# A change to a kernel

A Trainium2 kernel in raw Bass. Each change is traced through the code before it is run; then its result is given, and at the end why.

## The inputs

From the reference program:

~~~python
kernel_name = 'mk_gnn_ffn_d1_gnn_r32_b3fc09'
~~~

The reference program's inputs, by name, type and shape:

~~~text
x: float32 [10000, 768]
src: int32 [10000]
dst: int32 [10000]
L0_gnn_W_fc: float32 [64, 64]
L0_gnn_attn_l: float32 [12, 64]
L0_gnn_attn_r: float32 [12, 64]
L0_gnn_W_res: float32 [64, 64]
L0_ffn_slots: float32 [64, 768]
L0_ffn_scale: float32 [64]
L0_ffn_fc1_weight: float32 [64, 768, 96]
L0_ffn_fc1_bias: float32 [64, 96]
L0_ffn_fc2_weight: float32 [64, 96, 768]
L0_ffn_fc2_bias: float32 [64, 768]
L0_ffn_norm_weight: float32 [768]
~~~

## The kernel

This version passes the check below. Parts that the changes do not touch are left out, as marked.

~~~python
import concourse.bass as bass
from concourse import mybir
from concourse.alu_op_type import AluOpType as ALU
from contextlib import ExitStack
F32 = mybir.dt.float32
BF16 = mybir.dt.bfloat16
I32 = mybir.dt.int32
ACT = mybir.ActivationFunctionType
AX = mybir.AxisListType
P = 128
LAP = 6
# ... lines 12 to 19 stand in the diff
    def ring(self, depth):
        return self.slot % depth
    def div(self, depth):
        return self.lap * (LAP // depth) + self.slot // depth
    def after(self, depth):
        return not isinstance(self.t, int) or self.t >= depth
    def shift(self, by):
        over = (self.slot + by) // LAP
        return Step(self.t + by, self.lap + over, (self.slot + by) % LAP, P)
def ring_uses(tiles, depth, slot):
    return (tiles - slot + depth - 1) // depth
def walk(eng, full, unroll, tail_rows, body):
    for t in range(unroll):
        body(Step(t, 0, t, P))
    with eng.Fori(1, full // unroll) as lap:
        for k in range(unroll):
            body(Step(lap * unroll + k, lap, k, P))
    if tail_rows:
        body(Step(full, full // unroll, 0, tail_rows))
def build(nc, x, src, dst, w_cat, w_fc, attn, slots, scale, w1, b1t, w2, b2, norm_w, out):
    N, D = x.shape
    H, DH = attn.shape[1] // 2, w_fc.shape[0]
    S, _, F = w1.shape
    FULL, TAIL = N // P, N % P
    NT = FULL + 1
    C = D // P
    ET = 80
    EG = 4
    GROUPS = ET // EG
# ... lines 49 to 58 stand in the diff
    x1_dram = nc.dram_tensor("x1_dram", (N, D), F32).ap()
    ctx = ExitStack()
    with ctx:
        def sb(name, shape, dt=F32):
            return ctx.enter_context(nc.sbuf_tensor(name, shape, dt))
# ... lines 64 to 71 stand in the diff
        logits = sb("logits", [P, NT, S])
        src_i = sb("src_i", [P, ET], I32)
        dst_i = sb("dst_i", [P, ET], I32)
# ... lines 75 to 86 left out
        def scratch(name, shape, dt=F32):
            return ph.enter_context(nc.sbuf_tensor(name, shape, dt))
# ... lines 89 to 98 left out
        dst_ti = scratch("dst_ti", [P, ET], I32)
        hi_i = scratch("hi_i", [P, ET], I32)
# ... lines 101 to 106 stand in the diff
        scale_sb = scratch("scale_sb", [S, 1])
        s_norm = scratch("s_norm", [S, 4])
        xa = scratch("xa", [P, 6, D])
        ha = scratch("ha", [P, 2, D])
        haT = scratch("haT", [P, 2, D])
# ... lines 112 to 115 left out
        XR = 2 * EG
# ... lines 117 to 123 stand in the diff
        lk = scratch("lk", [P, EG, H])
# ... lines 125 to 127 left out
        smax = scratch("smax", [EG * H, P])
# ... lines 129 to 139 stand in the diff
        zo = scratch("zo", [P, 4, ROW])
# ... lines 141 to 144 left out
        rr = scratch("rr", [ET, ROW])
        ff = scratch("ff", [ET, ROW])
# ... lines 147 to 149 left out
        bwT = scratch("bwT", [ET, H, ET])
# ... lines 151 to 156 left out
        ph = ExitStack()
# ... lines 158 to 165 stand in the diff
        uT = scratch("uT", [P, D])
# ... lines 167 to 200 left out
        ps = ctx.enter_context(nc.psum_tensor("ps", [P, 8 * 512], F32))
        def bank(b, n=512, at=0):
            return ps[:, b * 512 + at:b * 512 + at + n]
        def sems(names):
            return [sem(n) for n in names.split()]
        s_in, s_edge_in, s_edge_pad, s_dstp, s_ident, s_pool = sems("s_in s_edge_in s_edge_pad s_dstp s_ident s_pool")
# ... lines 207 to 229 stand in the diff
            "g_init g_lt g_max g_new g_neg g_exp g_c g_cd g_back g_pg g_y g_l g_ym g_ya")
        f_in, f_d, f_p, f_a, f_h, f_y = sems("f_in f_d f_p f_a f_h f_y")
        f_w1 = [sem(f"f_w1_{i}") for i in range(4)]
        f_w2 = [sem(f"f_w2_{i}") for i in range(4)]
# ... lines 234 to 239 stand in the diff
            n = [start]
            def link(ins):
                n[0] += 1
                ins.then_inc(s, 1)
                eng.wait_ge(s, n[0])
# ... lines 245 to 247 left out
        def _(sp):
            sp.wait_ge(s_edge_pad, 2)
# ... lines 250 to 252 left out
                             lst[E_FULL * P:].rearrange("(a p) -> a p", a=1)).then_inc(s_edge_in, 16)
# ... lines 254 to 260 stand in the diff
            sp.wait_ge(s_edge_in, 64)
            sp.dma_start(dst_padded[:, :], e_dst[:, :]).then_inc(s_dstp, 16)
            def load_x(st):
# ... lines 264 to 272 stand in the diff
                             .rearrange("k p -> (k p)").partition_broadcast(P)).then_inc(e_row[gb], 16)
            def rows_out(lap, k):
                t = lap * XR + k
# ... lines 276 to 278 left out
                sp.dma_start(seg_rows[bass.ds(t * P, P), :], zo[:, k % 4, :]).then_inc(e_out[k % 4], 16)
# ... lines 280 to 323 left out
            def store_out(st):
                sp.wait_ge(o_o, st.t + 1)
                sp.dma_start(out[tile_rows(st), :], oo[0:st.rows, st.ring(3), :]).then_inc(o_out[st.ring(3)], 16)
            walk(sp, FULL, NU, TAIL, store_out)
            for i in range(3):
                sp.wait_ge(o_out[i], 16 * ring_uses(NT, 3, i))
        @block.gpsimd
# ... lines 331 to 336 stand in the diff
            g.memset(ones[:, :], 1.0).then_inc(s_pool, 1)
# ... lines 338 to 340 left out
            g.memset(table[:, :, :], 0.0).then_inc(s_pool, 1)
# ... lines 342 to 351 left out
            def rstd(st):
                b = st.ring(2)
                g.wait_ge(a_mv, st.t + 1)
                g.tensor_tensor(mva[:, b, 2:3], mva[:, b, 1:2], kc[:, 1:2], ALU.add).then_inc(a_ve, 1)
                g.wait_ge(a_ve, st.t + 1)
                g.tensor_tensor(mva[:, b, 3:4], mva[:, b, 2:3], kc[:, 0:1], ALU.pow).then_inc(a_rstd, 1)
# ... lines 358 to 401 stand in the diff
                                 in_offset=bass.IndirectOffsetOnAxis(ap=first_end[:, 0:1], axis=0)).then_inc(b_ff, 16)
            g.wait_ge(b_dve, 22)
            g.wait_ge(b_in, 16)
            g.indirect_dma_start(out=seg_rows[:, :], in_=ff[:, :], in_offset=None,
                                 out_offset=bass.IndirectOffsetOnAxis(ap=first_end[:, 0:1], axis=0)).then_inc(b_fix, 16)
            g.wait_ge(b_fix, 16)
# ... lines 408 to 423 stand in the diff
                u, r, s6 = st.t, st.ring(3), st.slot
                base = u * 6
                g.wait_ge(n_mv, u + 1)
                g.tensor_tensor(pw[:, 0:1], mvn[:, r, 1:2], kc[:, 2:3], ALU.mult).then_inc(n_pw, 1)
                g.wait_ge(n_pw, base + 1)
                g.tensor_tensor(pw[:, 1:2], pw[:, 0:1], kc[:, 3:4], ALU.add).then_inc(n_pw, 1)
# ... lines 430 to 457 left out
            for i in range(3):
                g.wait_ge(n_st[i], 16 * ring_uses(NT, 3, i))
            def load_x1(st):
# ... lines 461 to 463 left out
                g.dma_start(xo[0:st.rows, st.slot, :], x1_dram[tile_rows(st), :]).then_inc(o_x[st.slot], 16)
            walk(g, FULL, NU, TAIL, load_x1)
# ... lines 466 to 472 stand in the diff
            for i, m in enumerate((e_srcf, e_dstf, e_flag)):
                last = tr(bank(7, ET, i * ET), m[:, :], ident[0:ET, 0:ET])
            last.then_inc(s_pe, 1)
            pe.wait_ge(s_dve, 6)
# ... lines 477 to 479 left out
            pe.wait_ge(s_dve, 16)
# ... lines 481 to 495 stand in the diff
                pe.wait_ge(a_hh, st.t + 1)
                if st.after(2):
                    pe.wait_ge(a_ev, st.t - 1)
                for c in range(C):
                    last = tr(bank(2 * b, P, c * P), ha[:, b, c * P:(c + 1) * P], ident[:, :])
                last.then_inc(a_tr, 1)
# ... lines 502 to 506 left out
            def group(lap, gb, first):
# ... lines 508 to 520 left out
                for j in range(EG):
                    last = mm(ps[0:ET, 6 * 512:6 * 512 + P], hot_hi[:, gb, j, :], hot_lo[:, gb, j, :],
# ... lines 523 to 554 left out
            HH = H // 2
            for i in range(2):
                last = mm(ps[0:ET, i * 512:i * 512 + HH * ET], ones[0:ET, 0:ET],
                          bd[:, i * HH:(i + 1) * HH, :].rearrange("j h k -> j (h k)"), start=True, stop=True)
            last.then_inc(b_pe, 1)
            pe.wait_ge(b_act, 1)
            for h in range(H):
                at = (2 + h // HH) * 512 + (h % HH) * ET
                last = tr(ps[0:ET, at:at + ET], be[:, h, :], ident[0:ET, 0:ET])
# ... lines 564 to 579 stand in the diff
                if st.after(1):
                    pe.wait_ge(n_L, st.t)
                for c in range(C):
                    last = mm(bank(5, S), uT[:, c * P:(c + 1) * P], slT[:, c, :], start=(c == 0), stop=(c == C - 1))
                last.then_inc(n_lg, 1)
            def group_transpose(q, tiles, rows, first):
# ... lines 586 to 590 left out
                for j in range(tiles):
                    last = tr(ps[0:S, 6 * 512 + j * P:6 * 512 + j * P + rows], lg[0:rows, j, :],
# ... lines 593 to 602 left out
            def group_inputs(q, tiles, rows, s0, first):
# ... lines 604 to 606 left out
                for c in range(C):
                    for j in range(tiles):
                        last = mm(bank(7, S, c * S), uu[0:rows, s0 + j, c:D:C], pg[0:rows, j, :],
                                  start=(j == 0), stop=(j == tiles - 1))
                last.then_inc(g_y, 1)
# ... lines 612 to 635 stand in the diff
                last.then_inc(n_t3, 1)
                if k == 0 and st.after(3):
                    group_transpose(st.div(3) - 1, NG, P, isinstance(st.t, int) and st.t < 6)
# ... lines 639 to 645 stand in the diff
            group_back(QL - 1, NG, P)
            group_inputs(QL - 1, NG, P, NG, False)
            group_transpose(QL, 1, TAIL, False)
# ... lines 649 to 651 left out
            mm(bank(5, S), ones[0:S, :], cdiag[:, :], start=True, stop=True).then_inc(f_p, 1)
            pe.wait_ge(f_d, 3)
            def first_products(lap):
                for q in range(4):
                    pe.wait_ge(f_w1[q], 16 * (lap + 1))
                    for e in range(2):
                        s = lap * 8 + 2 * q + e
                        for c in range(C):
                            last = mm(ps[0:F, bass.ds(s, 1)], w1b[:, q, e, c * F:(c + 1) * F],
                                      yT[:, c, bass.ds(s, 1)], start=(c == 0), stop=(c == C - 1))
                    last.then_inc(f_h, 1)
            def second_products(lap):
                for q in range(4):
                    pe.wait_ge(f_w2[q], 16 * (lap + 1))
                    for e in range(2):
                        s = lap * 8 + 2 * q + e
                        for c in range(C):
                            last = mm(ps[:, bass.ds(512 + c * S + s, 1)], w2b[:, q, e, c * P:(c + 1) * P],
# ... lines 670 to 679 left out
            for c in range(C):
                last = tr(ps[0:S, 2 * 512 + c * P:2 * 512 + (c + 1) * P], y2T[:, c * S:(c + 1) * S], ident[:, :])
# ... lines 682 to 689 left out
            def out_step(st):
# ... lines 691 to 695 left out
                tr(ps[0:S, (4 + b) * 512:(4 + b) * 512 + P], ex[:, b, :], ident[:, :]).then_inc(o_t, 1)
# ... lines 697 to 699 left out
            walk(pe, FULL, NU, TAIL, out_step)
            mix(Step(FULL, FULL // NU, 0, P))
        @block.scalar
# ... lines 703 to 714 stand in the diff
                if st.after(2):
# ... lines 716 to 722 stand in the diff
                    table_out(st.t - 1 - NU, NU, P)
            act.wait_ge(s_pool, POOL_SET)
# ... lines 725 to 731 stand in the diff
            table_out(FULL, 1, TAIL)
            def group(lap, gb, first):
# ... lines 734 to 737 left out
                copy(flagT[:, 0:P], ps[0:EG * H, 4 * 512 + P:4 * 512 + 2 * P]).then_inc(e_flag_ev, 1)
# ... lines 739 to 743 left out
                for j in range(EG):
# ... lines 745 to 747 left out
                    copy(zo[:, j, D + H:ROW], eem[:, gb, 1, j, :]).then_inc(e_mcp, 1)
# ... lines 749 to 753 left out
            act.wait_ge(b_dve, 12)
# ... lines 755 to 765 stand in the diff
                act.wait_ge(g_neg, q + 1)
                if not first:
# ... lines 768 to 770 left out
                nc.scalar.activation(dT[:, 0:cols], ps[0:S, 6 * 512:6 * 512 + cols], ACT.Exp, bias=nneg[:, :],
                                     accum_out=dsum[:, :]).then_inc(g_exp, 1)
                nc.scalar.activation(cc[:, :], mrun[:, 1 - par, :], ACT.Exp, bias=nneg[:, :]).then_inc(g_c, 1)
# ... lines 774 to 780 stand in the diff
                nc.scalar.activation(usq[:, :], uu[:, st.slot, :], ACT.Square, accum_out=usum[:, r, :]).then_inc(n_sq, 1)
# ... lines 782 to 785 left out
                copy(uT[:, :], bank(0, D)).then_inc(n_ev3, 1)
                if st.after(1):
                    keep(st.shift(-1))
# ... lines 789 to 795 stand in the diff
            QL = FULL // NG
            group_exp(QL - 1, (QL - 1) % 2, NG * P, False)
            group_exp(QL, QL % 2, TAIL, False)
# ... lines 799 to 821 left out
        def _(dve):
            v = nc.vector
# ... lines 824 to 830 stand in the diff
            dve.wait_ge(s_copies, 2)
            link(v.tensor_scalar(e_flag[:, 1:P], e_eq[:, 1:P], -BIG, None, ALU.mult))
            dve.wait_ge(s_ident, 2)
            dve.wait_ge(s_pe, 2)
            v.tensor_copy(src_i[:, :], bank(7, ET)).then_inc(s_copies, 1)
            v.tensor_copy(flag_t[:, :], bank(7, ET, 2 * ET)).then_inc(s_copies, 1)
            v.tensor_scalar(dst_i[:, :], bank(7, ET, ET), float(N - 1), None, ALU.min).then_inc(s_copies, 1)
            v.tensor_copy(dst_ti[:, :], bank(7, ET, ET)).then_inc(s_copies, 1)
# ... lines 839 to 857 left out
            link(v.tensor_tensor(chain[:, :], chain[:, :], e_eq[:, 0:ET], ALU.mult))
            link(v.tensor_scalar(chain[:, :], chain[:, :], -1.0, BIG, ALU.add, ALU.mult))
            for half in range(2):
# ... lines 861 to 870 stand in the diff
            link(v.tensor_copy(slT[:, :, :].rearrange("p c s -> p (c s)"), bank(7, C * S)))
            def normalise(st):
                b = st.ring(2)
                dve.wait_ge(a_rstd, st.t + 1)
                if st.after(2):
                    dve.wait_ge(a_tr, st.t - 1)
                v.tensor_scalar(ha[:, b, :], xa[:, st.slot, :], mva[:, b, 0:1], mva[:, b, 3:4], ALU.subtract, ALU.mult)\
                    .then_inc(a_hh, 1)
                v.tensor_copy(table[:, bass.ds(st.t, 1), MEAN:RSTD + 1], mva[:, b, 0:4:3]).then_inc(a_mr, 1)
            def stats_step(st):
# ... lines 881 to 883 left out
                v.bn_stats(bna[:, b, 6:12], xa[:, st.slot, 512:D]).then_inc(a_bn, 1)
                dve.wait_ge(a_bn, st.t + 1)
                if st.after(2):
                    dve.wait_ge(a_mr, st.t - 1)
                if st.after(1):
                    normalise(st.shift(-1))
                v.bn_aggr(mva[:, b, 0:2], bna[:, b, :]).then_inc(a_mv, 1)
# ... lines 891 to 904 stand in the diff
                                iota_f[:, :].unsqueeze(1).broadcast_to([P, EG, P]), ALU.is_equal)
                v.tensor_tensor(hot_hi[:, gb, :, :], hi_f[:, bass.ds(t0, EG)].unsqueeze(2).broadcast_to([P, EG, ET]),
                                iota_f[:, 0:ET].unsqueeze(1).broadcast_to([P, EG, ET]), ALU.is_equal).then_inc(e_hot, 1)
                dve.wait_ge(e_sc, n + 1)
                v.scalar_tensor_tensor(lk[:, :, :], sc[:, :, :], SLOPE, sc[:, :, :], ALU.mult, ALU.max).then_inc(e_lk, 1)
# ... lines 910 to 917 left out
                v.tensor_tensor_scan(smax[:, ::-1], flagT[:, P:0:-1], pmax[:, ::-1], -BIG,
                                     ALU.add, ALU.max).then_inc(e_sm, 1)
                dve.wait_ge(e_hist, n + 1)
                v.tensor_tensor(deg[:, :], deg[:, :], ps[0:ET, 6 * 512:6 * 512 + P], ALU.add).then_inc(e_deg, 1)
                dve.wait_ge(e_sm, n + 1)
                v.tensor_tensor(dif[:, :], ps[0:EG * H, 4 * 512:4 * 512 + P], smax[:, :], ALU.subtract).then_inc(e_dif, 1)
                if not early:
# ... lines 925 to 948 stand in the diff
                    v.reciprocal(rl[:, b, :], bank(2 * b + 1, H, D - 512)).then_inc(e_rl, 1)
                    if not first:
# ... lines 951 to 957 stand in the diff
                rows(1)
                sums(0)
                rows(2)
# ... lines 961 to 984 left out
            HH = H // 2
# ... lines 986 to 1003 left out
            link(v.tensor_tensor(bcf[:, :], bcf[:, :], ff[:, LC:LC + H], ALU.mult))
            dve.wait_ge(b_pe, 5)
# ... lines 1006 to 1012 stand in the diff
                                 btot[:, :].unsqueeze(2).broadcast_to([ET, H, DH]), ALU.mult))
            link(v.tensor_tensor(fz, fz, bzv, ALU.add))
# ... lines 1015 to 1019 left out
            def hh(st):
                r = st.ring(3)
                dve.wait_ge(n_x[r], 16 * st.div(3) + 16)
# ... lines 1023 to 1036 stand in the diff
                dve.wait_ge(n_tok, st.t + 1)
                if st.after(3):
                    dve.wait_ge(g_lt, st.div(3))
                    dve.wait_ge(n_keep, st.t - 2)
                v.tensor_scalar(lg[:, r, :], bank(5, S), tok[:, r, :], None, ALU.mult).then_inc(n_L, 1)
# ... lines 1042 to 1061 left out
            def group_sum(q):
# ... lines 1063 to 1066 left out
                v.tensor_tensor(yT[:, :, :].rearrange("p c s -> p (c s)"), ytmp[:, :, :].rearrange("p c s -> p (c s)"),
                                bank(7, C * S), ALU.add).then_inc(g_ya, 1)
            def node_step(st):
                r, k = st.ring(3), st.slot % NG
                tail = isinstance(st.t, int) and st.t == FULL
                if not tail:
                    hh(st.shift(1))
# ... lines 1074 to 1080 stand in the diff
                dve.wait_ge(n_bn, st.t + 1)
                if st.after(1):
                    logits_of(st.shift(-1))
                v.bn_aggr(mvn[:, r, :], bnn[:, :]).then_inc(n_mv, 1)
                if k == 2 and st.after(5):
                    group_scale(st.div(3) - 1, isinstance(st.t, int) and st.t < 6)
                if st.after(6):
                    dve.wait_ge(g_y, st.div(3) - 1)
# ... lines 1089 to 1096 stand in the diff
                    group_max(st.div(3) - 1, (st.slot // NG + 1) % 2, NG * P)
# ... lines 1098 to 1104 stand in the diff
            group_max(QL - 1, (QL - 1) % 2, NG * P)
            group_scale(QL - 1, False)
# ... lines 1107 to 1168 left out
~~~

## The check

Each version is built for the chip and then run in the instruction-level simulator with its race detector on. The run must end, and the outputs must be finite and agree with the reference within bounds. A version can fail by a data race, a semaphore race, a deadlock, NaN or inf, wrong values, a read of memory that it has not written, or a refusal by the build. The simulator fills memory that was never written with NaN and refuses most reads of bytes that still belong to an earlier tile. The race detector takes semaphore waits and drains, with what follows from them, as order. Queue order serves between TensorE's matmuls and transposes, except in the row-tile case below; on another engine it does not order a compute instruction's write after an earlier compute instruction's read, whatever the distance. It also counts as data races, when nothing orders them, two engines on one PSUM bank and 32-partition quadrant, reads included; two matmuls from different row tiles of one tiling mode into one bank and quadrant; and two Pool instructions in which different Q7 cores both read or both write the same 16 partitions, the cores being counted from each operand's start partition. A wait on an engine's compute instruction covers its earlier compute instructions. Most reads of SBUF or PSUM bytes last written under another tensor's name are refused, padding included.

## Change 1, to the kernel above

~~~diff
--- before.py
+++ after.py
@@ -12,8 +12,8 @@
 BIG = 1.0e38
 EPS = 1e-5
 SLOPE = 0.2
-TAB = 32
-A2, MEAN, RSTD = 12, 24, 25
+TAB = 16
+MEAN, RSTD = 12, 13
 class Step:
     def __init__(self, t, lap, slot, rows):
         self.t, self.lap, self.slot, self.rows = t, lap, slot, rows
@@ -49,10 +49,14 @@
     PAD_NODE = ET * P - 1
     ROW = D + 2 * H
     NU = LAP
+    FC = 2 * DH + 4
+    A1C, A2C = 2 * DH, 2 * DH + 2
+    WIDE = C * FC
     POOL_SET = 10
     NG = 3
     LAPS_E = ET // (2 * EG)
     E_FULL, E_TAIL = src.shape[0] // P, src.shape[0] % P
+    node_rows = nc.dram_tensor("node_rows", (N, WIDE), F32).ap()
     node_table = nc.dram_tensor("node_table", (N, TAB), F32).ap()
     seg_rows = nc.dram_tensor("seg_rows", (ET * P, ROW), F32).ap()
     dst_padded = nc.dram_tensor("dst_padded", (ET, P), I32).ap()
@@ -64,8 +68,8 @@
         def sem(name):
             return ctx.enter_context(nc.semaphore(name))
         ident = sb("ident", [P, P])
-        wcat = sb("wcat", [P, DH])
-        avec = sb("avec", [P, C * 2 * H])
+        wres = sb("wres", [P, P])
+        wfc = sb("wfc", [P, C, FC])
         slT = sb("slT", [P, C, S])
         wn = sb("wn", [P, D])
         table = sb("table", [P, NT + 1, TAB])
@@ -101,6 +105,8 @@
         lo_i = scratch("lo_i", [P, ET], I32)
         iota_i = scratch("iota_i", [P, P], I32)
         wfc2 = scratch("wfc2", [DH, 2 * DH])
+        wfcT = scratch("wfcT", [P, DH])
+        frow = scratch("frow", [P, 3, WIDE])
         attn_sb = scratch("attn_sb", [DH, 2 * H])
         slots_sb = scratch("slots_sb", [S, D])
         slots_sq = scratch("slots_sq", [S, D])
@@ -117,7 +123,6 @@
         dst_row = scratch("dst_row", [P, 2, EG * P], I32)
         ix_s = scratch("ix_s", [P, 2, EG], I32)
         ix_d = scratch("ix_d", [P, 2, EG], I32)
-        tg_s = scratch("tg_s", [P, 2, EG, TAB])
         tg_d = scratch("tg_d", [P, 2, EG, TAB])
         dsc = scratch("dsc", [P, 2, EG])
         sc = scratch("sc", [P, EG, H])
@@ -129,11 +134,10 @@
         dif = scratch("dif", [EG * H, P])
         eeT = scratch("eeT", [EG * H, P])
         eem = scratch("eem", [P, 2, 2, EG, H])
-        wt = scratch("wt", [P, 2, EG, H])
         hot_hi = scratch("hot_hi", [P, 2, EG, ET], BF16)
         hot_lo = scratch("hot_lo", [P, 2, EG, P], BF16)
         deg = scratch("deg", [ET, P])
-        xg = scratch("xg", [P, XR, D])
+        xg = scratch("xg", [P, XR, WIDE])
         vv = scratch("vv", [P, 2, D])
         same = scratch("same", [P, 2, P])
         rl = scratch("rl", [P, 2, H])
@@ -158,8 +162,10 @@
         xn = scratch("xn", [P, 3, D])
         ixn = scratch("ixn", [P, 3, 1], I32)
         mr = scratch("mr", [P, 3, 2])
-        cat = scratch("cat", [P, 3, D + ROW])
-        catT = scratch("catT", [P, H * P])
+        hn = scratch("hn", [P, 3, D])
+        hnT = scratch("hnT", [P, D])
+        agg = scratch("agg", [P, 3, ROW])
+        gat = scratch("gat", [P, D])
         x1 = scratch("x1", [P, 3, D])
         uu = scratch("uu", [P, NU, D])
         usq = scratch("usq", [P, D])
@@ -207,23 +213,24 @@
         s_dve, s_pe, s_gp = sems("s_dve s_pe s_gp")
         s_copies, s_sq, s_slots = sems("s_copies s_sq s_slots")
         xa_in = [sem(f"xa_in_{i}") for i in range(6)]
-        a_bn, a_mv, a_ve, a_rstd, a_hh, a_mr, a_tr, a_ev, a_att, a_tab, a_out = sems(
-            "a_bn a_mv a_ve a_rstd a_hh a_mr a_tr a_ev a_att a_tab a_out")
+        a_bn, a_mv, a_ve, a_rstd, a_hh, a_mr, a_tr, a_ev, a_att, a_row, a_tab, a_out = sems(
+            "a_bn a_mv a_ve a_rstd a_hh a_mr a_tr a_ev a_att a_row a_tab a_out")
+        a_st = [sem(f"a_st_{i}") for i in range(3)]
         e_row = [sem(f"e_row_{i}") for i in range(2)]
         e_tab = [sem(f"e_tab_{i}") for i in range(2)]
         e_x = [sem(f"e_x_{i}") for i in range(XR)]
         e_out = [sem(f"e_out_{i}") for i in range(4)]
         e_ix, e_sc, e_lk, e_fb, e_dsc, e_tr, e_flag_ev, e_pm, e_sm, e_dif = sems(
             "e_ix e_sc e_lk e_fb e_dsc e_tr e_flag_ev e_pm e_sm e_dif")
-        e_exp, e_back, e_em, e_wt, e_hot, e_hist, e_deg, e_init = sems(
-            "e_exp e_back e_em e_wt e_hot e_hist e_deg e_init")
+        e_exp, e_back, e_em, e_hot, e_hist, e_deg, e_init = sems(
+            "e_exp e_back e_em e_hot e_hist e_deg e_init")
         e_vv, e_same, e_mm, e_rl, e_z, e_lcp, e_mcp, e_go = sems("e_vv e_same e_mm e_rl e_z e_lcp e_mcp e_go")
         b_in, b_ff, b_fix, b_dve, b_pe, b_act = sems("b_in b_ff b_fix b_dve b_pe b_act")
         n_x = [sem(f"n_x_{i}") for i in range(3)]
         n_ag = [sem(f"n_ag_{i}") for i in range(3)]
         n_st = [sem(f"n_st_{i}") for i in range(3)]
-        n_ix, n_mr, n_hh, n_t1, n_ev01, n_ev2, n_mm, n_x1, n_bn, n_mv, n_u, n_sq = sems(
-            "n_ix n_mr n_hh n_t1 n_ev01 n_ev2 n_mm n_x1 n_bn n_mv n_u n_sq")
+        n_ix, n_mr, n_hh, n_t1, n_ev1, n_mm, n_sum, n_x1, n_bn, n_mv, n_u, n_sq = sems(
+            "n_ix n_mr n_hh n_t1 n_ev1 n_mm n_sum n_x1 n_bn n_mv n_u n_sq")
         n_t3, n_ev3, n_lg, n_pw, n_gam, n_tok, n_L, n_keep, n_go = sems(
             "n_t3 n_ev3 n_lg n_pw n_gam n_tok n_L n_keep n_go")
         g_init, g_lt, g_max, g_new, g_neg, g_exp, g_c, g_cd, g_back, g_pg, g_y, g_l, g_ym, g_ya = sems(
@@ -234,6 +241,7 @@
         o_x = [sem(f"o_x_{i}") for i in range(6)]
         o_out = [sem(f"o_out_{i}") for i in range(3)]
         o_cw, o_cexp, o_ex, o_t, o_ev, o_mm, o_o = sems("o_cw o_cexp o_ex o_t o_ev o_mm o_o")
+        IN_DMAS = 16 * 10
         def tile_rows(st):
             return bass.ds(st.t * P, st.rows)
         def chain_of(eng, s, start=0):
@@ -254,7 +262,13 @@
             sp.dma_start(wfc2[:, 0:DH], w_fc[:, :]).then_inc(s_in, 16)
             sp.dma_start(wfc2[:, DH:2 * DH], w_fc[:, :]).then_inc(s_in, 16)
             sp.dma_start(attn_sb[:, :], attn[:, :]).then_inc(s_in, 16)
-            sp.dma_start(wcat[:, :], w_cat[:, :]).then_inc(s_in, 16)
+            for half in range(2):
+                rows = slice(half * DH, (half + 1) * DH)
+                sp.dma_start(wfcT[rows, :], w_cat[DH:2 * DH, :]).then_inc(s_in, 16)
+            sp.wait_ge(s_edge_pad, 3)
+            for half in range(2):
+                rows = slice(half * DH, (half + 1) * DH)
+                sp.dma_start(wres[rows, rows], w_cat[0:DH, :]).then_inc(s_in, 16)
             sp.dma_start(slots_sb[:, :], slots[:, :]).then_inc(s_in, 16)
             sp.dma_start(scale_sb[:, :], scale.rearrange("(s a) -> s a", a=1)).then_inc(s_in, 16)
             sp.dma_start(wn[:, :], norm_w.partition_broadcast(P)).then_inc(s_in, 16)
@@ -264,9 +278,20 @@
                 if st.after(6):
                     sp.wait_ge(a_hh, st.t - 5)
                 sp.dma_start(xa[0:st.rows, st.slot, :], x[tile_rows(st), :]).then_inc(xa_in[st.slot], 16)
-            walk(sp, FULL, NU, TAIL, load_x)
+            def store_row(st):
+                sp.wait_ge(a_row, st.t + 1)
+                sp.dma_start(node_rows[tile_rows(st), :], frow[0:st.rows, st.ring(3), :]).then_inc(a_st[st.ring(3)], 16)
+            def stats_io(st):
+                load_x(st)
+                if st.after(3):
+                    store_row(st.shift(-3))
+            walk(sp, FULL, NU, TAIL, stats_io)
+            for t in range(NT - 3, NT):
+                store_row(Step(t, t // NU, t % NU, P if t < FULL else TAIL))
             sp.wait_ge(s_dstp, 16)
             sp.wait_ge(a_tab, NT)
+            for i in range(3):
+                sp.wait_ge(a_st[i], 16 * ring_uses(NT, 3, i))
             def row_in(lap, gb):
                 sp.dma_start(dst_row[:, gb, :],
                              dst_padded[bass.ds(lap * 2 * EG + gb * EG, EG), :]
@@ -331,6 +356,7 @@
         def _(g):
             g.memset(e_src[:, :], 0).then_inc(s_edge_pad, 1)
             g.memset(e_dst[:, :], PAD_NODE).then_inc(s_edge_pad, 1)
+            g.memset(wres[:, :], 0.0).then_inc(s_edge_pad, 1)
             g.memset(ident[:, :], 0.0).then_inc(s_ident, 1)
             for i, v in enumerate((-0.5, EPS, 1.0 + EPS, EPS * EPS)):
                 g.memset(kc[:, i:i + 1], v).then_inc(s_pool, 1)
@@ -358,44 +384,41 @@
             walk(g, FULL, NU, TAIL, rstd)
             g.wait_ge(a_tab, NT)
             g.wait_ge(a_out, 16 * (FULL // NU + 1))
-            def table_rows(lap, gb, first):
+            for i in range(3):
+                g.wait_ge(a_st[i], 16 * ring_uses(NT, 3, i))
+            def group_rows(lap, gb, first):
                 if not first:
                     for j in range(EG):
                         g.wait_ge(e_x[gb * EG + j], lap * 16)
-                    g.wait_ge(e_tab[gb], lap * 32 * EG)
+                    g.wait_ge(e_tab[gb], lap * 16 * EG)
                     g.sem_inc(e_go, 1)
                 base = lap * XR + gb * EG
                 g.tensor_copy(ix_s[:, gb, :], src_i[:, bass.ds(base, EG)]).then_inc(e_ix, 1)
                 g.tensor_copy(ix_d[:, gb, :], dst_i[:, bass.ds(base, EG)]).then_inc(e_ix, 1)
                 g.wait_ge(e_ix, (lap * 2 + gb) * 2 + 2)
                 if not first:
-                    g.wait_ge(e_wt, lap * 2 + gb - 1)
-                    g.wait_ge(e_vv, (lap * 2 + gb - 1) * EG)
+                    g.wait_ge(e_sc, lap * 2 + gb - 1)
                 g.sem_inc(e_go, 1)
                 for j in range(EG):
-                    for ix, tg in ((ix_s, tg_s), (ix_d, tg_d)):
-                        g.indirect_dma_start(
-                            out=tg[:, gb, j, :], out_offset=None, in_=node_table[:, :],
-                            in_offset=bass.IndirectOffsetOnAxis(ap=ix[:, gb, j:j + 1], axis=0))\
-                            .then_inc(e_tab[gb], 16)
-            def x_rows(lap, gb, first):
+                    g.indirect_dma_start(
+                        out=tg_d[:, gb, j, :], out_offset=None, in_=node_table[:, :],
+                        in_offset=bass.IndirectOffsetOnAxis(ap=ix_d[:, gb, j:j + 1], axis=0))\
+                        .then_inc(e_tab[gb], 16)
                 for j in range(EG):
                     slot = gb * EG + j
                     if not first:
                         g.wait_ge(e_vv, (lap - 1) * XR + slot + 1)
                         g.sem_inc(e_go, 1)
                     g.indirect_dma_start(
-                        out=xg[:, slot, :], out_offset=None, in_=x[:, :],
+                        out=xg[:, slot, :], out_offset=None, in_=node_rows[:, :],
                         in_offset=bass.IndirectOffsetOnAxis(ap=ix_s[:, gb, j:j + 1], axis=0))\
                         .then_inc(e_x[slot], 16)
             g.wait_ge(s_dve, 16)
             for gb in range(2):
-                table_rows(0, gb, True)
-                x_rows(0, gb, True)
+                group_rows(0, gb, True)
             with g.Fori(1, LAPS_E) as lap:
                 for gb in range(2):
-                    table_rows(lap, gb, False)
-                    x_rows(lap, gb, False)
+                    group_rows(lap, gb, False)
             for j in range(4):
                 g.wait_ge(e_out[j], 16 * (ET // 4))
             g.indirect_dma_start(out=ff[:, :], out_offset=None, in_=seg_rows[:, :],
@@ -408,16 +431,16 @@
             def gather(st, first):
                 r, u = st.ring(3), st.t
                 if not first:
-                    g.wait_ge(n_t1, u - 2)
+                    g.wait_ge(n_sum, u - 2)
                     g.wait_ge(n_hh, u - 2)
                     g.wait_ge(n_ag[r], 16 * st.div(3))
                     g.sem_inc(n_go, 1)
                 g.tensor_copy(ixn[:, r, :], pos_i[:, bass.ds(u, 1)]).then_inc(n_ix, 1)
                 g.tensor_copy(mr[:, r, :], table[:, bass.ds(u, 1), MEAN:RSTD + 1]).then_inc(n_mr, 1)
-                g.memset(cat[:, r, D:D + ROW], 0.0).then_inc(n_ix, 1)
+                g.memset(agg[:, r, :], 0.0).then_inc(n_ix, 1)
                 g.wait_ge(n_ix, u * 2 + 2)
                 g.sem_inc(n_go, 1)
-                g.indirect_dma_start(out=cat[:, r, D:D + ROW], out_offset=None, in_=seg_rows[:, :],
+                g.indirect_dma_start(out=agg[:, r, :], out_offset=None, in_=seg_rows[:, :],
                                      in_offset=bass.IndirectOffsetOnAxis(ap=ixn[:, r, :], axis=0),
                                      bounds_check=ET * P - 1, oob_is_err=False).then_inc(n_ag[r], 16)
             def norms(st):
@@ -466,7 +489,7 @@
         @block.tensor
         def _(pe):
             mm, tr = nc.tensor.matmul, nc.tensor.transpose
-            pe.wait_ge(s_in, 16 * 7)
+            pe.wait_ge(s_in, IN_DMAS)
             mm(bank(6, 2 * H), wfc2[:, :], attn_sb[:, :], start=True, stop=True).then_inc(s_pe, 1)
             pe.wait_ge(s_ident, 2)
             pe.wait_ge(s_dve, 4)
@@ -481,15 +504,16 @@
             for c in range(C):
                 last = tr(bank(7, S, c * S), slots_sq[:, c * P:(c + 1) * P], ident[0:S, 0:S])
             last.then_inc(s_pe, 1)
-            pe.wait_ge(s_dve, 21)
+            pe.wait_ge(s_dve, 23)
             def attention(st):
                 b = st.ring(2)
                 pe.wait_ge(a_ev, st.t + 1)
                 if st.after(2):
+                    pe.wait_ge(a_row, st.t - 1)
                     pe.wait_ge(a_tab, st.t - 1)
                 for c in range(C):
-                    last = mm(bank(4 + b, 2 * H), haT[:, b, c * P:(c + 1) * P], avec[:, c * 2 * H:(c + 1) * 2 * H],
-                              start=(c == 0), stop=(c == C - 1))
+                    last = mm(bank(4 + 2 * b + c // 3, FC, c % 3 * FC), haT[:, b, c * P:(c + 1) * P], wfc[:, c, :],
+                              start=True, stop=True)
                 last.then_inc(a_att, 1)
             def stats_step(st):
                 b = st.ring(2)
@@ -564,16 +588,14 @@
             last.then_inc(b_pe, 1)
             pe.wait_ge(b_dve, 15)
             for h in range(H):
-                mm(ps[0:ET, 4 * 512 + h * DH:4 * 512 + (h + 1) * DH], bwT[:, h, :], rr[:, h:D:H],
+                mm(ps[0:ET, 4 * 512 + h * DH:4 * 512 + (h + 1) * DH], bwT[:, h, :], rr[:, h * DH:(h + 1) * DH],
                    start=True, stop=True)
                 last = mm(ps[0:ET, 6 * 512 + h:6 * 512 + h + 1], bwT[:, h, :], ones[0:ET, 0:1], start=True, stop=True)
             last.then_inc(b_pe, 1)
-            def cat_transposes(st):
-                r = st.ring(3)
-                pe.wait_ge(n_ag[r], 16 * st.div(3) + 16)
+            def x_transposes(st):
                 pe.wait_ge(n_hh, st.t + 1)
-                for h in range(H):
-                    last = tr(bank(0, P, h * P), cat[:, r, h:2 * D:H], ident[:, :])
+                for c in range(C):
+                    last = tr(bank(0, P, c * P), hn[:, st.ring(3), c * P:(c + 1) * P], ident[:, :])
                 last.then_inc(n_t1, 1)
             def slot_logits(st):
                 pe.wait_ge(n_ev3, st.t + 1)
@@ -612,24 +634,23 @@
             def node_mm(st):
                 k = st.slot % NG
                 tail = isinstance(st.t, int) and st.t == FULL
-                pe.wait_ge(n_ev01, st.t + 1)
-                pe.wait_ge(n_ev2, st.t + 1)
+                pe.wait_ge(n_ev1, st.t + 1)
                 if st.after(1):
-                    pe.wait_ge(n_x1, st.t)
-                for h in range(H):
-                    last = mm(bank(3, DH, h * DH), catT[:, h * P:(h + 1) * P], wcat[:, :], start=True, stop=True)
+                    pe.wait_ge(n_sum, st.t)
+                for c in range(C):
+                    last = mm(bank(3, P, c * P), hnT[:, c * P:(c + 1) * P], wres[:, :], start=True, stop=True)
                 last.then_inc(n_mm, 1)
                 if st.after(1):
                     slot_logits(st.shift(-1))
                 if not tail:
                     if st.after(1):
                         pe.wait_ge(n_ev3, st.t)
-                    cat_transposes(st.shift(1))
+                    x_transposes(st.shift(1))
                 if k == 2 and st.after(5):
                     q = st.div(3) - 1
                     group_back(q, NG, P)
                 if not tail:
-                    pe.wait_ge(n_ev01, st.t + 2)
+                    pe.wait_ge(n_ev1, st.t + 2)
                 pe.wait_ge(n_u, st.t + 1)
                 for c in range(C):
                     last = tr(bank(0, P, c * P), uu[:, st.slot, c * P:(c + 1) * P], ident[:, :])
@@ -639,7 +660,7 @@
                 if k == 2 and st.after(5):
                     group_inputs(st.div(3) - 1, NG, P, (st.slot + 1) % NU, isinstance(st.t, int) and st.t < 6)
             pe.wait_ge(b_fix, 16)
-            cat_transposes(Step(0, 0, 0, P))
+            x_transposes(Step(0, 0, 0, P))
             walk(pe, FULL, NU, TAIL, node_mm)
             slot_logits(Step(FULL, FULL // NU, 0, P))
             QL = FULL // NG
@@ -703,12 +724,20 @@
         def _(act):
             def copy(o, i):
                 return nc.scalar.activation(o, i, ACT.Copy)
-            act.wait_ge(s_in, 16 * 7)
+            act.wait_ge(s_in, IN_DMAS)
             nc.scalar.activation(slots_sq[:, :], slots_sb[:, :], ACT.Square, accum_out=s_norm[:, 0:1]).then_inc(s_sq, 1)
             def table_out(t0, k, rows):
                 act.dma_start(node_table[bass.ds(t0 * P, (k - 1) * P + rows), :]
                               .rearrange("(k p) c -> p k c", k=k),
                               table[0:rows, bass.ds(t0, k), :]).then_inc(a_out, 16)
+            def rows_of(st):
+                b, f = st.ring(2), st.ring(3)
+                out2 = ps[:, (4 + 2 * b) * 512:(6 + 2 * b) * 512].rearrange("p (k n) -> p k n", n=512)[:, :, 0:3 * FC]
+                if st.after(3):
+                    act.wait_ge(a_st[f], 16 * st.div(3))
+                copy(frow[:, f, :].rearrange("p (k n) -> p k n", k=2), out2).then_inc(a_row, 1)
+                copy(table[:, bass.ds(st.t, 1), 0:H].rearrange("p t (k c i) -> p (t k) c i", k=2, i=2),
+                     out2.rearrange("p k (c f) -> p k c f", f=FC)[:, :, :, A2C:FC]).then_inc(a_tab, 1)
             def stats_step(st):
                 b = st.ring(2)
                 act.wait_ge(a_tr, st.t + 1)
@@ -716,7 +745,7 @@
                     act.wait_ge(a_att, st.t - 1)
                 copy(haT[:, b, :], bank(2 * b, D)).then_inc(a_ev, 1)
                 if st.after(2):
-                    copy(table[:, bass.ds(st.t - 2, 1), 0:2 * H], bank(4 + b, 2 * H)).then_inc(a_tab, 1)
+                    rows_of(st.shift(-2))
                 if st.slot == 1 and st.after(NU):
                     act.wait_ge(a_tab, st.t - 1)
                     act.wait_ge(a_mr, st.t - 1)
@@ -725,7 +754,7 @@
             walk(act, FULL, NU, TAIL, stats_step)
             for t in (FULL - 1, FULL):
                 act.wait_ge(a_att, t + 1)
-                copy(table[:, t, 0:2 * H], bank(4 + t % 2, 2 * H)).then_inc(a_tab, 1)
+                rows_of(Step(t, t // NU, t % NU, P))
             act.wait_ge(a_tab, NT)
             act.wait_ge(a_mr, NT)
             table_out(FULL - NU, NU, P)
@@ -755,11 +784,11 @@
             nc.scalar.activation(be[:, :, :], bm[:, :, :], ACT.Exp).then_inc(b_act, 1)
             act.wait_ge(b_dve, 13)
             nc.scalar.activation(bcf[:, :], bdf[:, :], ACT.Exp).then_inc(b_act, 1)
-            def ev01(st):
+            def ev1(st):
                 act.wait_ge(n_t1, st.t + 1)
                 if st.after(1):
                     act.wait_ge(n_mm, st.t)
-                copy(catT[:, 0:1024], bank(0, 1024)).then_inc(n_ev01, 1)
+                copy(hnT[:, :], bank(0, D)).then_inc(n_ev1, 1)
             def keep(st):
                 copy(logits[:, bass.ds(st.t, 1), :], lg[:, st.ring(3), :]).then_inc(n_keep, 1)
             def group_exp(q, par, cols, first):
@@ -774,7 +803,7 @@
             def node_step(st):
                 r = st.ring(3)
                 if not (isinstance(st.t, int) and st.t == FULL):
-                    ev01(st.shift(1))
+                    ev1(st.shift(1))
                 act.wait_ge(n_u, st.t + 1)
                 if st.after(3):
                     act.wait_ge(n_tok, st.t - 2)
@@ -789,7 +818,7 @@
                 if st.slot % NG == 1 and st.after(4):
                     group_exp(st.div(3) - 1, (st.slot // NG + 1) % 2, NG * P, isinstance(st.t, int) and st.t < 6)
             act.wait_ge(b_fix, 16)
-            ev01(Step(0, 0, 0, P))
+            ev1(Step(0, 0, 0, P))
             walk(act, FULL, NU, TAIL, node_step)
             act.wait_ge(n_L, NT)
             keep(Step(FULL, FULL // NU, 0, P))
@@ -824,7 +853,7 @@
             link = chain_of(dve, s_dve)
             dve.wait_ge(s_edge_in, 64)
             v.memset(e_flag[:, 0:1], 0.0).then_inc(s_copies, 1)
-            v.memset(avec[:, :], 0.0).then_inc(s_copies, 1)
+            v.memset(wfc[:, :, :], 0.0).then_inc(s_copies, 1)
             link(v.tensor_copy(e_srcf[:, :], e_src[:, :]))
             link(v.tensor_copy(e_dstf[:, :], e_dst[:, :]))
             link(v.tensor_tensor(e_eq[:, 1:P], e_dstf[:, 1:P], e_dstf[:, 0:P - 1], ALU.not_equal))
@@ -861,10 +890,13 @@
                 for part in range(2):
                     at = half + part * H
                     link(v.tensor_copy(
-                        avec[half * DH:(half + 1) * DH, at:at + (2 * H + 2) * (C - 1) + 1:2 * H + 2],
-                        ps[half * DH:(half + 1) * DH, 6 * 512 + at:6 * 512 + part * H + H:2]))
+                        wfc[half * DH:(half + 1) * DH, :, A1C + 2 * part + half:A1C + 2 * part + half + 1],
+                        ps[half * DH:(half + 1) * DH, 6 * 512 + at:6 * 512 + part * H + H:2].unsqueeze(2)))
+            dve.wait_ge(s_in, IN_DMAS)
+            for half in range(2):
+                rows = slice(half * DH, (half + 1) * DH)
+                link(v.tensor_copy(wfc[rows, :, rows], wfcT[rows, :].unsqueeze(1).broadcast_to([DH, C, DH])))
             dve.wait_ge(s_gp, 2)
-            dve.wait_ge(s_in, 16 * 7)
             v.tensor_scalar(slots_sq[:, :], slots_sb[:, :], s_norm[:, 2:3], scale_sb[:, :], ALU.mult, ALU.mult)\
                 .then_inc(s_slots, 1)
             dve.wait_ge(s_pe, 4)
@@ -891,14 +923,21 @@
             walk(dve, FULL, NU, TAIL, stats_step)
             normalise(Step(FULL, FULL // NU, 0, P))
             dve.wait_ge(a_tab, NT)
+            for i in range(3):
+                dve.wait_ge(a_st[i], 16 * ring_uses(NT, 3, i))
             v.memset(flagT[:, P:P + 1], 0.0).then_inc(e_init, 1)
             v.memset(deg[:, :], 0.0).then_inc(e_init, 1)
             dve.wait_ge(e_init, 2)
             def group(lap, gb, first, early):
                 n = lap * 2 + gb
                 t0 = lap * XR + gb * EG
-                dve.wait_ge(e_tab[gb], 32 * EG * (lap + 1))
-                v.tensor_tensor(sc[:, :, :], tg_s[:, gb, :, 0:H], tg_d[:, gb, :, A2:A2 + H], ALU.add).then_inc(e_sc, 1)
+                dve.wait_ge(e_tab[gb], 16 * EG * (lap + 1))
+                for j in range(EG):
+                    dve.wait_ge(e_x[gb * EG + j], 16 * (lap + 1))
+                v.tensor_tensor(sc[:, :, :].rearrange("p k (c i) -> p k c i", i=2),
+                                xg[:, gb * EG:(gb + 1) * EG, :]
+                                .rearrange("p k (c f) -> p k c f", f=FC)[:, :, :, A1C:A1C + 2],
+                                tg_d[:, gb, :, 0:H].rearrange("p k (c i) -> p k c i", i=2), ALU.add).then_inc(e_sc, 1)
                 if not early:
                     dve.wait_ge(e_hist, n - 1)
                 v.tensor_tensor(hot_lo[:, gb, :, :], lo_f[:, bass.ds(t0, EG)].unsqueeze(2).broadcast_to([P, EG, P]),
@@ -925,24 +964,21 @@
                     dve.wait_ge(e_mcp, (n - 1) * EG)
                 dve.wait_ge(e_back, n + 1)
                 v.tensor_copy(eem[:, gb, :, :, :].rearrange("p a k h -> p (a k h)"), bank(5, 2 * EG * H)).then_inc(e_em, 1)
-                dve.wait_ge(e_em, n + 1)
-                v.tensor_tensor(wt[:, gb, :, :], eem[:, gb, 0, :, :],
-                                tg_s[:, gb, :, RSTD:RSTD + 1].broadcast_to([P, EG, H]), ALU.mult).then_inc(e_wt, 1)
                 dve.wait_ge(e_row[gb], 16 * (lap + 1))
                 dve.wait_ge(e_dsc, n + 1)
-                dve.wait_ge(e_wt, n + 1)
+                dve.wait_ge(e_em, n + 1)
                 def rows(j):
                     t, b = t0 + j, j % 2
                     if not first or j >= 2:
                         dve.wait_ge(e_mm, t - 1)
                     v.tensor_scalar(same[:, b, :], dst_row[:, gb, j * P:(j + 1) * P], dsc[:, gb, j:j + 1], None,
                                     ALU.is_equal).then_inc(e_same, 1)
-                    dve.wait_ge(e_x[gb * EG + j], 16 * (lap + 1))
-                    v.scalar_tensor_tensor(
-                        vv[:, b, :].rearrange("p (h d) -> p h d", d=DH),
-                        xg[:, gb * EG + j, :].rearrange("p (h d) -> p h d", d=DH), tg_s[:, gb, j, MEAN:MEAN + 1],
-                        wt[:, gb, j, :].unsqueeze(2).broadcast_to([P, H, DH]), ALU.subtract, ALU.mult)\
-                        .then_inc(e_vv, 1)
+                    v.tensor_tensor(
+                        vv[:, b, :].rearrange("p (c i d) -> p c i d", c=C, d=DH),
+                        xg[:, gb * EG + j, :].rearrange("p (c f) -> p c f", f=FC)[:, :, 0:2 * DH]
+                        .rearrange("p c (i d) -> p c i d", i=2),
+                        eem[:, gb, 0, j, :].rearrange("p (c i) -> p c i", i=2).unsqueeze(3)
+                        .broadcast_to([P, C, 2, DH]), ALU.mult).then_inc(e_vv, 1)
                 def sums(j):
                     t, b = t0 + j, j % 2
                     dve.wait_ge(e_mm, t + 1)
@@ -951,7 +987,7 @@
                         dve.wait_ge(e_out[j], 16 * n)
                     v.tensor_copy(zo[:, j, D:D + H], bank(2 * b + 1, H, D - 512)).then_inc(e_lcp, 1)
                     dve.wait_ge(e_rl, t + 1)
-                    v.tensor_tensor(zo[:, j, 0:D].rearrange("p (d h) -> p h d", h=H),
+                    v.tensor_tensor(zo[:, j, 0:D].rearrange("p (h d) -> p h d", h=H),
                                     bank(2 * b, D).rearrange("p (h d) -> p h d", d=DH),
                                     rl[:, b, :].unsqueeze(2).broadcast_to([P, H, DH]), ALU.mult).then_inc(e_z, 1)
                 rows(0)
@@ -1006,7 +1042,7 @@
             link(v.tensor_tensor(btot[:, :], bcf[:, :], ps[0:ET, 6 * 512:6 * 512 + H], ALU.add))
             link(v.reciprocal(btot[:, :], btot[:, :]))
             link(v.tensor_tensor(bcf[:, :], bcf[:, :], btot[:, :], ALU.mult))
-            fz = ff[:, 0:D].rearrange("k (d h) -> k h d", h=H)
+            fz = ff[:, 0:D].rearrange("k (h d) -> k h d", h=H)
             bzv = bz[:, :].rearrange("k (h d) -> k h d", d=DH)
             link(v.tensor_tensor(fz, fz, bcf[:, :].unsqueeze(2).broadcast_to([ET, H, DH]), ALU.mult))
             link(v.tensor_tensor(bzv, ps[0:ET, 4 * 512:4 * 512 + D].rearrange("k (h d) -> k h d", d=DH),
@@ -1023,14 +1059,8 @@
                 dve.wait_ge(n_mr, st.t + 1)
                 if st.after(3):
                     dve.wait_ge(n_t1, st.t - 2)
-                v.tensor_scalar(cat[:, r, 0:D].rearrange("p (d h) -> p h d", h=H),
-                                xn[:, r, :].rearrange("p (h d) -> p h d", d=DH), mr[:, r, 0:1], mr[:, r, 1:2],
+                v.tensor_scalar(hn[:, r, :], xn[:, r, :], mr[:, r, 0:1], mr[:, r, 1:2],
                                 ALU.subtract, ALU.mult).then_inc(n_hh, 1)
-            def ev2(st):
-                dve.wait_ge(n_t1, st.t + 1)
-                if st.after(1):
-                    dve.wait_ge(n_mm, st.t)
-                v.tensor_copy(catT[:, 1024:H * P], bank(2)).then_inc(n_ev2, 1)
             def logits_of(st):
                 r = st.ring(3)
                 dve.wait_ge(n_lg, st.t + 1)
@@ -1074,7 +1104,10 @@
                 dve.wait_ge(n_mm, st.t + 1)
                 if st.after(3):
                     dve.wait_ge(n_st[r], 16 * st.div(3))
-                v.scalar_tensor_tensor(x1[:, r, :], bank(3, D), 0.0, xn[:, r, :], ALU.max, ALU.add).then_inc(n_x1, 1)
+                dve.wait_ge(n_ag[r], 16 * st.div(3) + 16)
+                v.tensor_tensor(gat[:, :], bank(3, D), agg[:, r, 0:D], ALU.add).then_inc(n_sum, 1)
+                dve.wait_ge(n_sum, st.t + 1)
+                v.scalar_tensor_tensor(x1[:, r, :], gat[:, :], 0.0, xn[:, r, :], ALU.max, ALU.add).then_inc(n_x1, 1)
                 dve.wait_ge(n_x1, st.t + 1)
                 v.bn_stats(bnn[:, 0:6], x1[:, r, 0:512])
                 v.bn_stats(bnn[:, 6:12], x1[:, r, 512:D]).then_inc(n_bn, 1)
@@ -1089,8 +1122,6 @@
                 dve.wait_ge(n_mv, st.t + 1)
                 v.scalar_tensor_tensor(uu[:, st.slot, :], x1[:, r, :], mvn[:, r, 0:1], wn[:, :],
                                        ALU.subtract, ALU.mult).then_inc(n_u, 1)
-                if not tail:
-                    ev2(st.shift(1))
                 if k == 0 and st.after(6):
                     group_sum(st.div(3) - 2)
                 if k == 1 and st.after(4):
@@ -1098,7 +1129,6 @@
                 if k == 2 and st.after(5):
                     group_weights(st.div(3) - 1, NG, P, (st.slot + 1) % NU)
             hh(Step(0, 0, 0, P))
-            ev2(Step(0, 0, 0, P))
             walk(dve, FULL, NU, TAIL, node_step)
             logits_of(Step(FULL, FULL // NU, 0, P))
             QL = FULL // NG
~~~

### Trace

1. Hunks in order.
- Constants: TAB becomes 16, MEAN and RSTD become 12 and 13, A2 goes.
- FC, A1C, A2C, WIDE and the DRAM tensor `node_rows` appear.
- `wcat`/`avec` become `wres`/`wfc`; scratch `wfcT` and `frow` are added.
- `tg_s` and `wt` go; `xg` widens to WIDE.
- `cat`/`catT` become `hn`, `hnT`, `agg`, `gat`.
- Semaphores: `a_row`, `a_st`, `n_sum`, `n_ev1` in; `e_wt`, `n_ev01`, `n_ev2` out; IN_DMAS = 160.
- SP: new weight loads, `store_row`. Pool: `wres` memset, `group_rows`, `agg` gather.
- PE: attention into banks 4..7, head-major boundary products, `x_transposes`, `node_mm` with `wres`.
- ACT: `rows_of`, `ev1`. DVE: `wfc` build, `sc`, `vv`, `zo`, `fz`, `hh`, `gat`; `ev2` goes.

2. Sizes. The old `catT[:, 1024:H * P]` filled one 512 bank, so H = 12. With DH = 64, D = 768 and C = 6. Then FC = 132, WIDE = 792, ROW = 792. Three chunks take 396 columns, inside one bank of 512. Edge scratch loses 1024 B of `tg_s` and gains 768 B of `xg`. Node scratch loses 18720 + 6144 = 24864 B and gains 9216 + 3072 + 9504 + 3072 = 24864 B. Persistent memory gains 3168 + 512 and loses 576 + 256, while each table tile saves 64 B. Stats scratch gains 9504 + 256 B; the total cannot be formed.

3. Does s_in add up? `wfc2` twice, `attn_sb`, `wfcT` twice, `wres` twice, `slots_sb`, `scale_sb`, `wn`: ten, hence 160. PE, ACT and DVE all wait for it. The `wres` diagonal loads follow `sp.wait_ge(s_edge_pad, 3)`, and the third memset is `wres`. The earlier wait for 2 still means `e_src` and `e_dst`, since one engine increments in sequence.

4. s_dve: the old 21 is 16, four `avec` links and `slT`. Two more links make 23. The `wfc` memset is covered by `dve.wait_ge(s_copies, 2)`. Columns 128 + 2*part + half receive heads of parity `half`, six values shaped [64,6,1] on both sides. The two diagonal blocks receive w_cat[64:128]. Moving that linear map before the weighted sum over edges keeps the value, and the bias-free product of a zero row stays zero.

5. Attention banks. Tile t = 0 uses banks 4 and 5, t = 1 uses 6 and 7. Setup used 6 and 7, but `pe.wait_ge(s_dve, 23)` follows the `slT` read. Tile 2 waits for a_row >= 1 and a_tab >= 1, so both ACT reads of tile 0 are over. `rows_of(0)` sits in ACT step 2 behind a_att >= 1. The transposes use banks 0 to 3, so no bank is shared. Each matmul is start=True with its own columns and accumulates nothing, so clearing the bank's bits costs nothing, as the Trainium skill's PSUM page explains: bits are cleared, not data.

6. Are the copies legal? `out2` is [P,2,396]; the advanced-details page of the Trainium skill allows one instruction to read several PSUM banks. The table copy is [P,2,3,2] on both sides, and head = 6k + 2c + i. The merge "(t k)" has t of size 1; the builder's treatment of it is not printed, and the shape is sound.

7. `frow` ring and deadlock. `rows_of(3)` waits a_st[0] >= 16, posted by `store_row(0)` in SP step 3, which needs a_row 1 from ACT step 2. Generally SP step t issues load t first, then needs a_row t-2 from ACT step t-1; that step needs normalise(t-1), done in DVE step t after load t. No cycle. In lap 1, k = 0, shift(-3) gives t = 3, slot 3, ring 0. The tail step stores FULL-3, and the closing loop stores FULL-2 to FULL with TAIL rows last.

8. Could edge buffers overwrite `frow` while a store reads it? SP, Pool and DVE each wait all three a_st totals before edge writes. ACT's edge writes follow DVE's. The same Pool wait orders `node_rows` before its gathers, and `a_out` orders the table.

9. `group_rows`, lap 1, gb 0: e_x >= 16 for four slots and e_tab[0] >= 64 free `ix_s` and `ix_d`. e_sc >= 1 frees `tg_d[0]`. For slot 0, e_vv >= 1 says group 0's row 0 is consumed, and `sc` came earlier on DVE. Four gathers per group give 64, matching DVE's `16 * EG * (lap + 1)`. Last lap, gb 1: n = 19, e_sc >= 18, met by group 17.

10. DVE `sc` waits e_tab and e_x for all four slots, so `vv` needs no second wait. `sc` reads [4,6,2] with strides 792, 132, 1, and adds table columns 0:12. `vv` has three free dims [6,2,64] per operand, inside the three 3-D patterns the Trainium skill gives for this instruction. `eem` is now read until row 3; its next writer in that slot is two groups later, after e_mm waits that follow e_vv. `dve.wait_ge(e_em, n + 1)` precedes the first read. rstd needs no multiply, as `ha` already holds it.

11. Layout. `zo` is now (h d), `fz` (h d), `rr[:, h * DH:...]` contiguous, `agg[:, r, 0:D]` added to head-major bank 3. All agree. Boundary lines 986 to 1003 are unprinted.

12. Node loop. `x_transposes(t+1)` writes banks 0 and 1 after n_ev3 >= t; u's transposes wait n_ev1 >= t+2. `hnT` is rewritten after n_mm. `hn[r]` is rewritten after n_t1 >= t-2, a wait that stays in `hh`, so losing `ev2` drops nothing. Bank 3 (spilling into 4) is rewritten after n_sum >= t.

13. `agg[r]`: Pool waits n_sum >= u-2, the reader of tile u-3; the memset completes by n_ix before the gather; DVE waits n_ag. `gat` has one buffer: the next write follows `dve.wait_ge(n_x1, st.t + 1)`. Does n_sum close a cycle with Pool's norms? sum(t) needs n_mm and the gathers for t and t+1, while norms for t-1 are needed only later in the step. A gather up to three tiles ahead cannot block it. First writes into node scratch follow n_mr, n_t1 or a b_fix wait.

14. Forecast: no fault found in the printed lines. The riskiest access is the `frow` store overlapping the reuse of stats scratch, closed by `dve.wait_ge(a_st[i], 16 * ring_uses(NT, 3, i))` and its Pool and SP twins. Residual risk lies in the size-1 merge and the unprinted space total. A pass is expected.

Verdict before the run: it passes the check (chance of passing: 83 in 100).

### Result

The version passed the check.

## Why change 1 passed

A near version failed with a data race:

~~~text
RaceCondition: Single-core race (core 0)
WRITE(deg) without proper synchronization with prior op READ(frow) that updates a_st_1 to 416, but this WRITE only waited on a_st_1 >= 400. The prior op is SDMA packets on HWDGE queue of SP (qSPDynamicHW) engines 0,1,2,3,4,5,6,7,8,9,10,11,12,13,14,15 (#170 on engine 0).
Prior Instruction I-206 :  SP DMACopy wait:S[a_row]>=77 out=[dt.float32@node_rows_set+7704576:[[792, 128], [1, 792]]] in=[dt.float32@frow_set+792:[[2376, 128], [1, 792]]] queue=qSPDynamicHW mode=Copy oob_is_err=True cce_op=AluOpType.bypass single_packet=False ant_dge_precooked=True  update:S[a_st_1]+=16
[cut]
~~~

From that version to this one:

~~~diff
--- before.py
+++ after.py
@@ -291,4 +291,6 @@
             sp.wait_ge(s_dstp, 16)
             sp.wait_ge(a_tab, NT)
+            for i in range(3):
+                sp.wait_ge(a_st[i], 16 * ring_uses(NT, 3, i))
             def row_in(lap, gb):
                 sp.dma_start(dst_row[:, gb, :],
@@ -922,4 +924,6 @@
             normalise(Step(FULL, FULL // NU, 0, P))
             dve.wait_ge(a_tab, NT)
+            for i in range(3):
+                dve.wait_ge(a_st[i], 16 * ring_uses(NT, 3, i))
             v.memset(flagT[:, P:P + 1], 0.0).then_inc(e_init, 1)
             v.memset(deg[:, :], 0.0).then_inc(e_init, 1)
~~~

The easiest place to break was the hand-over of stats scratch to edge scratch while `node_rows` stores still read `frow`. In the near version the only wait printed just before the DVE memsets was `dve.wait_ge(a_tab, NT)`. That proves ACT had finished writing `frow`, not that the stores had finished reading it.

The message gives the numbers. The store waits `a_row` >= 77, so it is tile 76, and 76 mod 3 is ring slot 1; 7704576 / 792 is row 9728 = 76 × 128. Tile 76 is that slot's 26th use, and its completion brings `a_st_1` to 416. The 400 that DVE did have most likely came through ACT: `act.wait_ge(a_st[f], 16 * st.div(3))` for tile 76 is 16 × 25, and it precedes that tile's `a_tab` increment. The write of `deg` could therefore overtake the last read of slot 1.

The added DVE loop waits `16 * ring_uses(NT, 3, i)` for every slot, 26 × 16 = 416 for slot 1, before the memsets. The deciding rule is the checker's: between a DMA and a compute instruction, only waits and drains, with what follows from them, count as order. The Trainium skill's DMA page agrees that data has landed only at the full completion count.

The trace in hindsight. Step 8 decided it, with step 14 naming the same line: each engine that writes edge scratch here first waits all `a_st` totals, or, as ACT does by that step, writes only after an engine that has waited them. The near run confirms that risk. One tally is incomplete. Step 2, "loses 1024 B of `tg_s`", omits 384 B of `wt` and 512 B from `tg_d` narrowing to 16 columns, so edge scratch loses 1920 B against 768 B gained. The other printed counts recheck. Step 8 on ACT's edge writes, step 10 on `e_mm` following `e_vv`, and step 13 on the order of Pool's norms rested on left-out lines. The pass settles the size-1 merge and the space total for the builder; nothing was run on a chip.

To carry over. When a change adds DMA stores from scratch that a later phase reuses, a safe check is that every engine writing the reused bytes waits the full final count of each store semaphore, itself or through an engine that it waits for; the producing engine's own semaphore, or the count reached through a ring-reuse wait, does not by itself cover the last store of a slot.
